# A change to a kernel

A Trainium2 kernel in raw Bass. Each change is traced through the code before it is run; then its result is given, and at the end why.

## The inputs

The reference program's inputs, by name, type and shape:

~~~text
L0_attn_x: float32 [4, 512, 128]
L0_attn_wq: float32 [1024, 128]
L0_attn_bq: float32 [1024]
L0_attn_wk: float32 [1024, 128]
L0_attn_bk: float32 [1024]
L0_attn_wv: float32 [1024, 128]
L0_attn_bv: float32 [1024]
L0_attn_wo: float32 [128, 1024]
L0_attn_bo: float32 [128]
L0_ffn_keys: float32 [16, 128]
L0_ffn_w1: float32 [16, 512, 128]
L0_ffn_b1: float32 [16, 512]
L0_ffn_w2: float32 [16, 128, 512]
L0_ffn_b2: float32 [16, 128]
L0_ffn_rw: float32 [16, 128]
L0_ffn_rb: float32 [16]
L0_c: float32 [4, 128]
L0_wmod: float32 [128, 768]
~~~

## The kernel

This version passes the check below. Parts that the changes do not touch are left out, as marked.

~~~python
import concourse.bass as bass
from concourse import mybir
from contextlib import ExitStack
B, S, E = 4, 512, 128
H, DH = 16, 64
HP = H * DH // 128
TOK = B * S
QT = S // 128
NX, F, TOPK = 16, 512, 4
FT = F // 128
UNITS = HP * B
STEPS = UNITS * QT
WS = 16.0
SCORE_SCALE = DH ** -0.5
EPS = 1e-5
NEG = -1.0e30
LAG = 3
ROUND = float(2 ** 23)
GROUPS = B // 2
ROWS = 2 * S * TOPK
TILES = ROWS // 128 + NX - 1
PT_BLOCKS = 3 * (QT - 1) + QT
# ... lines 23 to 30 stand in the diff
        return ("n", u - 2) if u >= 2 else None
    if i == 2:
        return ("k", u + 2) if u + 2 < UNITS else None
    if hp == 1:
        return ("wo", b - 1, 1) if b else ("bvwo",)
    if hp == 5:
        return ("wo", b, 0)
    if b + 1 < B:
        return {0: None, 2: ("v", b + 1, 0), 3: ("v", b + 1, 1), 4: ("v", b + 1, 2),
                6: ("v", b + 1, 3), 7: ("v", b + 1, 4)}[hp]
# ... lines 41 to 46 stand in the diff
        return ("ln1", b + 1)
    if i == 0 and b and hp in (4, 5):
        return ({4: "ln2", 5: "logit"}[hp], b - 1)
    if i == 1 and b and hp == 6:
        return ("count", b - 1)
    if i == 0 and b == 0 and hp == 4:
        return ("logc",)
    return None
LN_ORDER = [(1, 0), (1, 1), (1, 2), (2, 0), (1, 3), (2, 1), (2, 2), (2, 3)]
LN_AT = {key: n + 1 for n, key in enumerate(LN_ORDER)}
# ... lines 57 to 61 left out
def middle_counts():
# ... lines 63 to 69 left out
    for n, job in enumerate(order):
# ... lines 71 to 73 left out
def adaln_block(nc, x, c_t, wmod, w_qkv, b_qk, bv_t, wo_t, bo_rows, keys_t, rw_t, rb_row, w12, b1_t, b2,
                cos_sin, future, identity, tri, numbers, spare, out):
# ... lines 76 to 80 left out
    JOBS, JOB_AT, JOB_DONE = middle_counts()
    with ExitStack() as ctx:
        def sb(name, shape, dt=f32):
            return ctx.enter_context(nc.sbuf_tensor(name, shape, dt))
        def sem(name):
            return ctx.enter_context(nc.semaphore(name))
# ... lines 87 to 92 left out
        w_hi = sb("w_hi", [128, 3, 1024], f16)
        w_lo = sb("w_lo", [128, 3, 1024], f16)
        wo_sb = sb("wo_sb", [128, HP * E])
        vo = [sb(f"vo{n}", [128, HP, QT, 128]) for n in range(2)]
# ... lines 97 to 100 left out
        def early(cols, dt=f32):
            words = cols if dt == f16 else 2 * cols
            at[0] -= words
            part = fw_flat[:, at[0]:at[0] + words]
            return part if dt == f16 else part.bitcast(dt)
        w_raw = early(3 * 1024)
        future_raw = early(128)
        bv_wide = early(HP * 128).rearrange("p (g e) -> p g e", g=HP)
        wm = early(6 * 128).rearrange("p (m e) -> p m e", m=6)
        silu_b = early(B * 128).rearrange("p (b e) -> p b e", b=B)
        zero = early(2 * E, f16)
# ... lines 112 to 121 stand in the diff
        rope = sb("rope", [128, 2, S])
        bqk = sb("bqk", [128, 2, HP])
        bv_col = sb("bv_col", [128, HP])
        bo_b = sb("bo_b", [128, E])
        c_col = sb("c_col", [128, B])
        c_tmp = sb("c_tmp", [128, B])
        silu_c = sb("silu_c", [128, B])
        mod_t = sb("mod_t", [128, 2, B])
# ... lines 130 to 155 left out
        ones = sb("ones", [128, 128])
        minus = sb("minus", [128, NX])
# ... lines 158 to 160 left out
        ones_h = sb("ones_h", [128, 128], f16)
# ... lines 162 to 180 left out
        part_h = sb("part_h", [2, 128], f16)
# ... lines 182 to 185 left out
        def late(cols, dt=f32):
            words = cols if dt == f32 else cols // 2
            part = vo[0][:, :, :, :].rearrange("p g i d -> p (g i d)")[:, end[0]:end[0] + words]
# ... lines 189 to 198 left out
        y_all = vo[1][:, :, :, :].rearrange("p g i d -> p (g i d)")
# ... lines 200 to 204 left out
        bank = [ctx.enter_context(nc.psum_tensor(f"bank{n}", [128, 512], f32)) for n in range(4)]
        pair = [ctx.enter_context(nc.psum_tensor(f"pair{n}", [128, 2, 512], f32)) for n in range(2)]
        bank += [pair[n // 2][:, n % 2, :] for n in range(4)]
        ld_c, ld_wm, ld_k, ld_b, ld_bv = sem("ld_c"), sem("ld_wm"), sem("ld_k"), sem("ld_b"), sem("ld_bv")
        ld_wv, ld_wqk, ld_wo = sem("ld_wv"), sem("ld_wqk"), sem("ld_wo")
        ld_x = [sem(f"ld_x{b}") for b in range(B)]
        consts, zeroed, cleared, bias_scaled, masks_here = (sem(n) for n in (
            "consts", "zeroed", "cleared", "bias_scaled", "masks_here"))
        silu_e, silu_v, mod_mm, mod_ev, wide_mm, wide_ev = (sem(n) for n in (
            "silu_e", "silu_v", "mod_mm", "mod_ev", "wide_mm", "wide_ev"))
# ... lines 215 to 221 stand in the diff
        score_mm, maxed, exp_done, pt_mm, pt_a, pt_b, pv_mm, o_inv, o_ev = (sem(n) for n in (
            "score_mm", "maxed", "exp_done", "pt_mm", "pt_a", "pt_b", "pv_mm", "o_inv", "o_ev"))
        fw_ld, fw_hi, fw_lo, fw2_ld = sem("fw_ld"), sem("fw_hi"), sem("fw_lo"), sem("fw2_ld")
        half_sum, gated, added = sem("half_sum"), sem("gated"), sem("added")
        tok_norm, tok_scaled, tok_ready, row_hi, row_lo = sem("tok_norm"), sem("tok_scaled"), sem("tok_ready"), sem("row_hi"), sem("row_lo")
        keys_done, shifted, top_exp, w4_ready, taken_ready, slots_ready, owner_ready = (sem(n) for n in (
            "keys_done", "shifted", "top_exp", "w4_ready", "taken_ready", "slots_ready", "owner_ready"))
        b2_hi_done, b2_split, b2_out, b2_here = sem("b2_hi_done"), sem("b2_split"), sem("b2_out"), sem("b2_here")
        scattered = [sem(f"scattered{g}") for g in range(GROUPS)]
        ld_xt = [sem(f"ld_xt{n}") for n in range(XT)]
        up_mm, gelu_done, down_mm, y_ev = (sem(n) for n in (
            "up_mm", "gelu_done", "down_mm", "y_ev"))
        expert_here, meta_here = sem("expert_here"), sem("meta_here")
        ld_meta = [sem(f"ld_meta{n}") for n in range(XT)]
# ... lines 236 to 241 stand in the diff
            return hb[:, b, S:2 * S]
        def rows_of(b):
# ... lines 244 to 250 stand in the diff
            engine.wait_ge(masks_here, 2)
        block = ctx.enter_context(nc.Block())
        @block.sync
        def _(sp):
# ... lines 255 to 269 stand in the diff
            for b in range(1, B):
                load_x(b)
            sp.dma_start(k_t[:, :], keys_t).then_inc(ld_k, 16)
            sp.dma_start(rw_sb[:, :], rw_t).then_inc(ld_k, 16)
            sp.dma_start(rb_sb[:, :], rb_row).then_inc(ld_k, 16)
            sp.dma_start(tri_sb[:, :], tri).then_inc(ld_k, 16)
            sp.dma_start(num[:, :], numbers).then_inc(ld_k, 16)
            sp.dma_start(b1_sb[:, :, :], b1_t).then_inc(ld_k, 16)
# ... lines 278 to 299 left out
            def load_tile(J):
                g, j = divmod(J, TILES)
# ... lines 302 to 323 left out
            for J in range(GROUPS * TILES):
                load_tile(J)
                if J == ADD_UP - 2:
                    sp.wait_ge(mid_free, JOB_DONE[("wo", B - 1, 1)])
# ... lines 328 to 337 left out
        def _(pe):
            mm = nc.tensor.matmul
            def three(dst, a_hi, a_lo, b_hi, b_lo):
                mm(dst, a_hi, b_hi, start=True, stop=False)
                mm(dst, a_hi, b_lo, start=False, stop=False)
                return mm(dst, a_lo, b_hi, start=False, stop=True)
            def take_bank(job):
                n = JOB_AT[job] - 1
                if n:
                    pe.wait_ge(mid_free, JOB_DONE[JOBS[n - 1]])
                else:
                    pe.wait_ge(mod_ev, 1)
            pe.wait_ge(ld_wm, 32)
            pe.wait_ge(silu_v, 1)
            for n in range(2):
                last = mm(bank[0][:, n * B:(n + 1) * B], wm[:, n, :], silu_c[:, :], start=True, stop=True)
            last.then_inc(mod_mm, 1)
            pe.wait_ge(ln_xn, 1)
# ... lines 356 to 373 stand in the diff
                t, part = divmod(k, 2)
# ... lines 375 to 396 stand in the diff
                    project(job[1], "qk".index(kind))
                    return
                take_bank(job)
                if kind == "n":
                    pe.wait_ge(o_inv, job[1] + 1)
                    for i in range(QT):
                        for a in range(2):
                            last = mm(bank[0][a * 64:a * 64 + 64, i * 128:(i + 1) * 128],
                                      row_inv[:, 2 * i + a:2 * i + a + 1].broadcast_to([128, DH]),
                                      ident[:, :], start=True, stop=True)
                elif kind == "ln1":
                    pe.wait_ge(ln_xn, job[1] + 1)
                    for t in range(QT):
                        last = nc.tensor.transpose(bank[0][:, t * 128:(t + 1) * 128], tok_f32[:, t, :], ident[:, :])
# ... lines 411 to 416 stand in the diff
                    pe.wait_ge(ld_wo, 16)
                    for hp in range(HP):
                        last = mm(bank[0][:, 0:E], bv_wide[:, hp, :], wo_sb[:, hp * E:(hp + 1) * E],
                                  start=hp == 0, stop=hp == HP - 1)
                elif kind == "logc":
                    pe.wait_ge(keys_done, 2)
                    mm(bank[0][:, 0:NX], ones[:, :], k_neg[:, :], start=True, stop=False)
                    last = mm(bank[0][:, 0:NX], ones[0:1, :], rb_sb[0:1, :], start=False, stop=True)
                elif kind == "wo":
# ... lines 426 to 428 left out
                    for i in range(QT):
                        toks = slice(i * 128, (i + 1) * 128)
                        for hp in heads:
                            last = mm(bank[0][:, toks], ot[:, hp % 4, toks], wo_sb[:, hp * E:(hp + 1) * E],
                                      start=i == 0 and hp % 4 == 0, stop=hp % 4 == 3, skip_group_check=True)
                elif kind == "ln2":
                    pe.wait_ge(tok_ready, job[1] + 1)
                    for t in range(QT):
                        last = nc.tensor.transpose(bank[0][:, t * 128:(t + 1) * 128], tok_f32[:, t, :], ident[:, :])
                elif kind == "logit":
                    pe.wait_ge(mid_free, JOB_DONE[("ln2", job[1])])
                    for t in range(QT):
                        toks = slice(t * 128, (t + 1) * 128)
                        mm(bank[0][:, t * NX:(t + 1) * NX], h_f32[:, toks], k_w[:, :], start=True, stop=False)
                        last = mm(bank[0][:, t * NX:(t + 1) * NX], mid[:, toks], minus[:, :], start=False, stop=True)
                elif kind == "count":
# ... lines 445 to 448 left out
                    last = mm(every, tri_sb[:, :], part, start=True, stop=False, skip_group_check=True)
                    for t in range(1, QT):
                        last = mm(every[:, t:QT, :], ones_h[:, :], part[:, 0:QT - t, :], start=False, stop=False, skip_group_check=True)
                    if second:
                        for t in range(QT):
                            mm(every, ones_h[:, :], taken[:, 0, t:t + 1, :].broadcast_to([128, QT, NX]),
                               start=False, stop=False, skip_group_check=True)
                        for n in range(2 * QT):
                            last = mm(bank[0][:, QT * NX:(QT + 1) * NX], ones_h[:, :], taken[:, n // QT, n % QT, :],
                                      start=False, stop=n == 2 * QT - 1, skip_group_check=True)
                last.then_inc(mid_ready, 1)
            def scores(u, i):
                g = u * QT + i
                if i == 0:
                    pe.wait_ge(rot_sum, u * 2 + 2)
# ... lines 464 to 472 stand in the diff
                    mm(pair[i % 2][:, a, 0:n], qk[rows, u % 2, 0, i * 128:(i + 1) * 128], qk[rows, u % 2, 1, 0:n],
                       start=True, stop=False, skip_group_check=True)
                for a in range(2):
                    last = mm(pair[i % 2][:, a, n - 128:n], ident_b[:, :], future_b[:, :], start=False, stop=True, skip_group_check=True)
                last.then_inc(score_mm, 1)
            def transposes(g):
                i = g % QT
                for a in range(2):
                    pe.wait_ge(exp_done, g * 2 + a + 1)
                    if g:
                        pe.wait_ge((pt_a, pt_b)[a], g)
                    for j in range(i + 1):
                        last = nc.tensor.transpose(bank[2 + a][:, j * 128:(j + 1) * 128],
                                                   p_sb[i][a][:, j * 128:(j + 1) * 128], ident[:, :])
                    last.then_inc(pt_mm, 1)
            def values(u):
                b, hp = divmod(u, HP)
                pe.wait_ge(pt_a, (u + 1) * QT)
# ... lines 491 to 500 stand in the diff
                                  pt_sb[a][:, 4 * j:3 * j + QT, :], start=j == 0, stop=j == QT - 1, skip_group_check=True)
                last.then_inc(pv_mm, 1)
            for g in range(STEPS + QT):
                u, i = divmod(g, QT)
                if u < UNITS:
                    scores(u, i)
                    if slot_a(u, i):
                        job_on_pe(slot_a(u, i))
# ... lines 509 to 516 left out
            def up(J):
# ... lines 518 to 523 left out
                for f in range(FT):
                    cols = slice(f * 128, (f + 1) * 128)
                    last = three(bank[4 + J % 3][:, cols], w1_now[J % 2][:, 0, cols], w1_now[J % 2][:, 1, cols],
                                 xt[J % XT][:, 0, :], xt[J % XT][:, 1, :])
                last.then_inc(up_mm, 1)
            def down(J):
# ... lines 530 to 534 left out
                dst = bank[2 + J % 2][:, 0:E]
                mm(dst, part_h[:, :], b2_now[J % 4][:, :], start=True, stop=False)
                for f in range(FT):
                    cols = slice(f * 128, (f + 1) * 128)
                    last = mm(dst, g_f32[J % GR][:, cols], w2_now[J % 4][:, cols], start=False, stop=f == FT - 1)
                last.then_inc(down_mm, 1)
            for J in range(GROUPS * TILES + FLAG):
                if J < GROUPS * TILES:
                    up(J)
                if J in TAIL:
                    job_on_pe(TAIL[J])
                if J >= FLAG:
                    down(J - FLAG)
        @block.scalar
        def _(act):
# ... lines 550 to 558 stand in the diff
                else:
                    act.wait_ge(ln_f32, 1)
                A(h_hi(b), h_f32, ACT.Copy).then_inc(ln_hi, 1)
            def unscale(u, m):
                n = 2 * u + m
                if n >= 2:
                    act.wait_ge(rot_sum, n - 1)
                elif n == 0:
                    act.wait_ge(bias_scaled, 1)
                act.wait_ge(mid_ready, JOB_AT[("qk"[m], u)])
                A(raw[m][:, :], bank[0][:, :], ACT.Identity, bias=bqk[:, m, u % HP:u % HP + 1],
                  scale=(-SCORE_SCALE / WS, 1.0 / WS)[m]).then_inc(mid_free, 1)
# ... lines 571 to 599 stand in the diff
                if u:
                    act.wait_ge(pt_mm, 2 * ((u - 1) * QT + i + 1))
                for a in range(2):
                    k = 2 * i + a
                    A(p_sb[i][a][:, 0:n], pair[i % 2][:, a, 0:n], ACT.Exp, bias=row_max[u % 2][:, k:k + 1], scale=-1.0,
                      accum_out=row_sum[u % 2][:, k:k + 1]).then_inc(exp_done, 1)
            def evacuate(g):
                i = g % QT
                act.wait_ge(pt_mm, g * 2 + 1)
                A(pt_sb[0][:, i:4 * i + 1:3, :], bank[2][:, 0:(i + 1) * 128].rearrange("p (j k) -> p j k", k=128), ACT.Copy).then_inc(pt_a, 1)
            def job_on_act(job):
                kind = job[0]
                if kind in ("q", "k"):
                    unscale(job[1], "qk".index(kind))
                elif kind == "n":
                    act.wait_ge(mid_ready, JOB_AT[job])
                    A(ot[:, job[1] % 4, :], bank[0][:, :], ACT.Copy).then_inc(mid_free, 1)
                elif kind == "v":
                    act.wait_ge(mid_ready, JOB_AT[job])
                    dst, src = v_out(job[1], job[2], bank[0][:, :])
                    A(dst, src, ACT.Copy, scale=1.0 / WS).then_inc(mid_free, 1)
                elif kind == "ln2":
                    act.wait_ge(mid_ready, JOB_AT[job])
                    act.wait_ge(ln_lo, min(B, job[1] + 3))
                    A(h_f32, bank[0][:, :], ACT.Copy).then_inc(mid_free, 1)
                    A(mid[:, :], bank[0][:, :], ACT.Square).then_inc(mid_free, 1)
            def row_round(b):
                act.wait_ge(tok_ready, b + 1)
                A(rows_of(b)[:, :, 0:E], tok_f32, ACT.Copy).then_inc(row_hi, 1)
            def top_exps(b):
                act.wait_ge(shifted, b + 1)
                A(w4[:, b, :, :], w4[:, b, :, :], ACT.Exp).then_inc(top_exp, 1)
            def expert_high(e):
# ... lines 633 to 635 left out
                A(fw[:, e, 0, :], stage[:, :], ACT.Copy, scale=WS).then_inc(fw_hi, 1)
            for g in range(STEPS + QT):
                u, i = divmod(g, QT)
                b, hp = divmod(u, HP)
# ... lines 640 to 654 left out
                if b == 0 and hp == 6 and i == 0:
                    act.wait_ge(ld_k, 16 * 7)
                    A(b2_hl[:, 0, :], b2_raw[:, :], ACT.Copy, scale=WS).then_inc(b2_hi_done, 1)
# ... lines 658 to 663 left out
            def gelu(J):
# ... lines 665 to 669 left out
                for f in range(FT):
                    cols = slice(f * 128, (f + 1) * 128)
                    A(g_f32[J % GR][:, cols], bank[4 + J % 3][:, cols], ACT.Gelu, bias=b1_now[J % 3][:, f:f + 1],
                      scale=1.0 / WS).then_inc(gelu_done, 1)
# ... lines 674 to 682 left out
        def _(dve):
# ... lines 684 to 692 left out
            v.memset(ones[:, :], 1.0).then_inc(consts, 1)
            v.memset(half[:, :], -0.5).then_inc(consts, 1)
# ... lines 695 to 699 left out
            step(v.tensor_tensor(silu_c[:, :], c_col[:, :], c_tmp[:, :], ALU.mult))
            v.tensor_copy(silu_b, silu_c[:, :].unsqueeze(2).broadcast_to([128, B, 128])).then_inc(silu_v, 1)
# ... lines 702 to 706 left out
                    v.bn_aggr(mv[:, t, :], stats[:, t, :]).then_inc(dve_own, 1)
                settle(QT)
                v.tensor_scalar_add(var_e[:, :], mv[:, :, 1], EPS).then_inc(ln_var, 1)
            def normalise(ln, b):
                dve.wait_ge(ln_rstd, LN_AT[(ln, b)])
                for t in range(QT):
                    last = v.tensor_scalar(tok_f32[:, t, :], x_tok[:, b * QT + t, :], mv[:, t, 0:1], rstd[:, t:t + 1],
                                           ALU.subtract, ALU.mult)
# ... lines 715 to 724 stand in the diff
            dve.wait_ge(mod_mm, 1)
# ... lines 726 to 737 stand in the diff
                if n >= 2:
                    dve.wait_ge(rot_sum, n - 1)
                dve.wait_ge(mid_free, JOB_DONE[("qk"[m], u)])
                v.memset(waited[:, m:m + 1], 0.0)
                v.stream_shuffle(rot_s[m][:, :], raw[m][:, :], neighbours).then_inc(swapped, 1)
# ... lines 743 to 772 stand in the diff
                                axis=AX.X, op=ALU.min).then_inc(maxed, 1)
            def evacuate(g):
                i = g % QT
                dve.wait_ge(pt_mm, g * 2 + 2)
                v.tensor_copy(pt_sb[1][:, i:4 * i + 1:3, :], bank[3][:, 0:(i + 1) * 128].rearrange("p (j k) -> p j k", k=128)).then_inc(pt_b, 1)
            def invert(u):
                dve.wait_ge(exp_done, u * 8 + 8)
                if u:
                    dve.wait_ge(mid_ready, JOB_AT[("n", u - 1)])
                v.reciprocal(row_inv[:, :], row_sum[u % 2][:, :]).then_inc(o_inv, 1)
            def keep_size(n, part):
                gate, sign = (gate_a, gate_b)[n][:, :, :], mid[:, :].rearrange("p (b e) -> p b e", b=B)
                if part == 0:
                    step(v.tensor_scalar(sign, gate, 0.0, 2.0, ALU.is_ge, ALU.mult))
                elif part == 1:
                    step(v.scalar_tensor_tensor(gate, gate, -1.0, gate, ALU.mult, ALU.max))
                elif part == 2:
                    step(v.tensor_scalar_max(gate, gate, 0.25))
                else:
                    v.scalar_tensor_tensor(gate, sign, -1.0, gate, ALU.add, ALU.mult).then_inc(gates_kept, 1)
            def job_on_dve(job):
                kind = job[0]
                if kind == "n":
                    dve.wait_ge(mid_free, JOB_DONE[job])
                    dve.wait_ge(pv_mm, job[1] + 1)
                    v.tensor_tensor(ot[:, job[1] % 4, :], bank[1][:, :], ot[:, job[1] % 4, :], ALU.mult).then_inc(o_ev, 1)
                elif kind == "ln1":
                    dve.wait_ge(mid_ready, JOB_AT[job])
                    v.tensor_scalar(h_f32, bank[0][:, :], mod_t[:, 1, job[1]:job[1] + 1], mod_t[:, 0, job[1]:job[1] + 1],
                                    ALU.mult, ALU.add).then_inc(mid_free, 1)
                elif kind == "bvwo":
                    dve.wait_ge(mid_ready, JOB_AT[job])
                    v.tensor_tensor(bo_b[:, :], bank[0][:, 0:E], bo_b[:, :], ALU.add).then_inc(mid_free, 1)
                elif kind == "logc":
                    dve.wait_ge(mid_ready, JOB_AT[job])
                    v.tensor_copy(logit_c[:, :], bank[0][:, 0:NX]).then_inc(mid_free, 1)
                elif kind == "wo":
                    b, part = job[1:]
                    dve.wait_ge(mid_ready, JOB_AT[job])
                    src = bank[0][:, :].rearrange("p (i e) -> p i e", i=QT)
                    dst = mid[:, :].rearrange("p (i e) -> p i e", i=QT)
                    if part == 0:
                        if b:
                            dve.wait_ge(added, b)
                        v.tensor_tensor(dst, src, bo_b[:, :].unsqueeze(1).broadcast_to([128, QT, E]), ALU.add).then_inc(mid_free, 1)
                    else:
                        dve.wait_ge(mid_free, JOB_DONE[("wo", b, 0)])
                        v.tensor_tensor(dst, src, dst, ALU.add).then_inc(mid_free, 1)
            def take_logits(b):
                dve.wait_ge(mid_ready, JOB_AT[("logit", b)])
                v.tensor_tensor(logit[:, :, :], bank[0][:, 0:QT * NX].rearrange("p (t x) -> p t x", t=QT),
                                logit_c[:, :].unsqueeze(1).broadcast_to([128, QT, NX]), ALU.add).then_inc(mid_free, 1)
            def choose(b, part):
                each = [128, QT, TOPK, NX]
                if part == 0:
                    dve.wait_ge(mid_free, JOB_DONE[("logit", b)])
# ... lines 829 to 831 left out
                    v.tensor_tensor(w4[:, b, :, :], top[:, :, 0:TOPK], top[:, :, 0:1].broadcast_to([128, QT, TOPK]),
                                    ALU.subtract).then_inc(shifted, 1)
# ... lines 834 to 845 left out
            def weights_of(b, part):
# ... lines 847 to 850 left out
                if part == 0:
# ... lines 852 to 854 left out
                    step(v.tensor_tensor(w4[:, b, :, :], w4[:, b, :, :], w4_sum[:, :].unsqueeze(2).broadcast_to([128, QT, TOPK]),
                                         ALU.mult))
                elif part == 1:
                    dve.wait_ge(row_lo, b + 1)
                    step(v.tensor_tensor(spread[:, :, :, :], hot, w4[:, b, :, :].unsqueeze(3).broadcast_to(each), ALU.mult))
                    step(v.tensor_reduce(rows_of(b)[:, :, 2 * E + 2 * NX:ROW].bitcast(f32),
                                         spread[:, :, :, :].rearrange("p t k x -> p t x k"), axis=AX.X, op=ALU.add))
                else:
                    step(v.tensor_tensor(spread[:, :, :, :], hot, own_row.unsqueeze(3).broadcast_to(each), ALU.mult))
                    step(v.tensor_reduce(back_row[:, :, :], spread[:, :, :, :].rearrange("p t k x -> p t x k"), axis=AX.X, op=ALU.add))
                    v.tensor_copy(rows_of(b)[:, :, 2 * E:2 * E + 2 * NX].bitcast(u32), back_row[:, :, :]).then_inc(w4_ready, 1)
            def ranks(b):
# ... lines 867 to 869 left out
                v.tensor_copy(rank[:, b % 2, :, :], bank[0][:, 0:QT * NX].rearrange("p (t x) -> p t x", t=QT)).then_inc(mid_free, 1)
                dve.wait_ge(mid_free, JOB_DONE[("count", b)])
            def place(g, part):
                grid = tmp[0:1, :, :].rearrange("p a s -> p (a s)")[:, 0:TILES * NX].rearrange("p (j x) -> p j x", j=TILES)
                shape = [1, TILES, NX]
                if part == 0:
                    step(v.tensor_scalar(blocks[:, :], count[:, :], 1.0 / 128, 63.5 / 128, ALU.mult, ALU.add))
                    step(v.tensor_scalar_add(blocks[:, :], blocks[:, :], ROUND))
                    step(v.tensor_scalar_add(blocks[:, :], blocks[:, :], -ROUND))
                elif part == 1:
                    step(v.tensor_tensor_scan(upto[:, :], ones[:, 0:NX], blocks[:, :], 0.0, ALU.mult, ALU.add))
                    step(v.tensor_tensor(first_row[:, :], upto[:, :], blocks[:, :], ALU.subtract))
                    step(v.tensor_scalar(first_row[:, :], first_row[:, :], 128.0, None, ALU.mult))
# ... lines 883 to 889 left out
            def place_rows(g, n, part):
                each = [128, QT, TOPK, NX]
                if part == 0:
                    step(v.tensor_tensor(rank[:, n, :, :], rank[:, n, :, :],
                                         first_row[:, :].unsqueeze(1).broadcast_to([128, QT, NX]), ALU.add))
                    step(v.tensor_tensor(onehot[:, n, :, :, :], onehot[:, n, :, :, :],
                                         rank[:, n, :, :].unsqueeze(2).broadcast_to(each), ALU.mult))
                else:
                    step(v.tensor_reduce(slot_f[:, :, :], onehot[:, n, :, :, :], axis=AX.X, op=ALU.add))
                    v.tensor_copy(slot[:, 2 * g + n, :, :], slot_f[:, :, :]).then_inc(slots_ready, 1)
            def prepare(hp, i):
                if hp == 0 and i == 3:
                    dve.wait_ge(ld_bv, 32)
                    v.tensor_copy(bv_wide, bv_col[:, :].unsqueeze(2).broadcast_to([128, HP, 128])).then_inc(bv_here, 1)
                if hp == 1 and i == 0:
# ... lines 905 to 912 stand in the diff
                    keep_size(1, i)
                if hp == 7 and i == 0:
                    dve.wait_ge(b2_hi_done, 1)
                    v.scalar_tensor_tensor(b2_hl[:, 1, :], b2_raw[:, :], WS, b2_hl[:, 0, :], ALU.mult, ALU.subtract).then_inc(b2_split, 1)
            def follow(b, hp, i):
                at = (hp, i)
                if at == (3, 0):
                    normalise(2, b)
# ... lines 921 to 945 left out
                    place_rows(0, 1, 0)
                else:
                    place_rows(0, 1, 1)
            for g in range(STEPS + QT):
                u, i = divmod(g, QT)
                b, hp = divmod(u, HP)
                if u < UNITS:
                    take_max(u, i)
# ... lines 954 to 959 stand in the diff
                    evacuate(g - LAG)
                if b and u < UNITS and (hp, i) == (2, 3):
                    dve.wait_ge(added, b)
                    statistics(b - 1)
                if i % 2 == 1 and u + 2 < UNITS:
                    rotate(u + 2, i // 2)
                if u >= UNITS:
                    continue
                if i == 2 and u % 2 == 1:
                    e = u // 2
                    dve.wait_ge(fw_hi, e + 1)
                    v.scalar_tensor_tensor(fw[:, e, 1, :], stage[:, :], WS, fw[:, e, 0, :], ALU.mult, ALU.subtract).then_inc(fw_lo, 1)
# ... lines 972 to 986 left out
            def output_rows(J):
# ... lines 988 to 992 left out
                v.tensor_scalar(y_sb[J % YR], bank[2 + J % 2][:, 0:E], gate_now[:, J % YR:J % YR + 1], None,
                                ALU.mult).then_inc(y_ev, 1)
            def add_up(g, n):
# ... lines 996 to 1000 left out
                step(v.tensor_tensor(total, total, gate_b[:, t // QT, :], ALU.mult))
                v.tensor_tensor(x_tok[:, t, :], x_tok[:, t, :], total, ALU.add).then_inc(fin[g], 1)
            experts = {}
            def place_expert(J):
                g, j = divmod(J, TILES)
# ... lines 1006 to 1062 left out
        def _(pool):
# ... lines 1064 to 1069 left out
            def rsqrt(ln, b):
                pool.wait_ge(consts, 2)
                pool.wait_ge(ln_var, LN_AT[(ln, b)])
                g.tensor_tensor(rstd[:, :], var_e[:, :], half[:, :], ALU.pow).then_inc(ln_rstd, 1)
            def rotated(u, m):
                n = 2 * u + m
                pool.wait_ge(swapped, n + 1)
                if u not in SIN_ON_DVE:
                    g.tensor_tensor(rot_s[m][:, :], rot_s[m][:, :], rope[:, 1, :], ALU.mult).then_inc(sin_done, 1)
                g.tensor_tensor(raw[m][:, :], raw[m][:, :], rope[:, 0, :], ALU.mult).then_inc(cos_done, 1)
# ... lines 1080 to 1087 left out
            def tokens_low(b):
                pool.wait_ge(ln_hi, b + 1)
                g.tensor_tensor(h_lo(b), h_f32, h_hi(b), ALU.subtract).then_inc(ln_lo, 1)
            every = [128, QT, E]
            def add_attention(b):
                pool.wait_ge(gates_kept, 1)
                pool.wait_ge(mid_free, JOB_DONE[("wo", b, 1)])
                part = mid[:, :].rearrange("p (t e) -> p t e", t=QT)
                tiles = x_tok[:, b * QT:(b + 1) * QT, :]
                g.tensor_tensor(part, part, gate_a[:, b, :].unsqueeze(1).broadcast_to(every), ALU.mult).then_inc(gated, 1)
# ... lines 1098 to 1104 stand in the diff
                g.tensor_tensor(tok_f32, tok_f32, shift_b[:, b, :].unsqueeze(1).broadcast_to(every), ALU.add).then_inc(tok_ready, 1)
            def rows_low(b):
                pool.wait_ge(row_hi, b + 1)
                g.tensor_tensor(rows_of(b)[:, :, E:2 * E], tok_f32, rows_of(b)[:, :, 0:E], ALU.subtract).then_inc(row_lo, 1)
            def send(group, n, k):
                t = group * 2 * QT + n
                if n == 0 and k == 0:
                    pool.wait_ge(cleared, 32 * GROUPS)
                if k == 0:
                    pool.wait_ge(slots_ready, 2 * group + n // QT + 1)
                    pool.wait_ge(row_lo, 2 * group + n // QT + 1)
                    pool.wait_ge(w4_ready, 2 * group + n // QT + 1)
                b, tile = divmod(t, QT)
                g.indirect_dma_start(out=xg[group], out_offset=bass.IndirectOffsetOnAxis(ap=slot[:, b, tile, k:k + 1], axis=0),
                                     in_=hb_words[:, b, tile * (ROW // 2):(tile + 1) * (ROW // 2)], in_offset=None).then_inc(scattered[group], 16)
            def give(J):
                group = J // TILES
                pool.wait_ge(meta_here, J + 1)
                pool.wait_ge(y_ev, J + 1)
# ... lines 1124 to 1130 stand in the diff
            for u in range(UNITS):
                b, hp = divmod(u, HP)
                for m in range(2):
                    if b + 1 < B and (hp, m) == (0, 0):
                        rsqrt(1, b + 1)
                    if b + 1 < B and (hp, m) == (1, 1):
                        tokens_low(b + 1)
                    if b and (hp, m) == (2, 0):
                        add_attention(b - 1)
# ... lines 1140 to 1162 left out
def kernel(**inputs):
# ... lines 1164 to 1170 left out
    laid = {
        "x": arr("L0_attn_x").reshape(TOK, E),
        "c_t": arr("L0_c").T,
        "wmod": arr("L0_wmod"),
        "w_qkv": np.concatenate([w.T for w in (wq, wk, wv)], axis=1),
        "b_qk": np.stack([v.reshape(HP, 128).T for v in (bq, bk)], axis=1),
# ... lines 1177 to 1187 left out
        "tri": np.triu(np.ones((128, 128), np.float16), 1),
# ... lines 1189 to 1201 left out
    laid["future"] = np.where(key > query, -NEG, 0.0).astype(np.float32)
# ... lines 1203 to 1213 left out
~~~

## The check

Each version is built for the chip and then run in the instruction-level simulator with its race detector on. The run must end, and the outputs must be finite and agree with the reference within bounds. A version can fail by a data race, a semaphore race, a deadlock, NaN or inf, wrong values, a read of memory that it has not written, or a refusal by the build. The simulator fills memory that was never written with NaN and refuses most reads of bytes that still belong to an earlier tile.

## Change 1, to the kernel above

~~~diff
--- before.py
+++ after.py
@@ -23,8 +23,12 @@
 XT, YR, GR = 8, 32, 4
 ROW = 2 * E + 4 * NX
 FLAG = 2
+FIRST_VALUES_A = {(0, 1): 0, (0, 3): 2, (1, 1): 4}
+FIRST_VALUES_B = {(0, 2): 6, (1, 2): 1, (2, 1): 3, (2, 2): 5, (3, 1): 7}
 def slot_a(u, i):
     b, hp = divmod(u, HP)
+    if (u, i) in FIRST_VALUES_A:
+        return ("v", 0, FIRST_VALUES_A[u, i])
     if i == 0:
         return ("q", u + 2) if u + 2 < UNITS else None
     if i == 1:
@@ -41,6 +45,8 @@
     return None
 def slot_b(u, i):
     b, hp = divmod(u, HP)
+    if (u, i) in FIRST_VALUES_B:
+        return ("v", 0, FIRST_VALUES_B[u, i])
     if i == 2 and b + 1 < B and hp in (3, 4, 6):
         return ("v", b + 1, {3: 5, 4: 6, 6: 7}[hp])
     if i == 0 and hp == 1 and b + 1 < B:
@@ -112,10 +118,8 @@
         b2_raw = early(E)[0:NX, :]
         b2_hl = early(2 * E, f16)[0:NX, :].rearrange("x (n e) -> x n e", n=2)
         EARLY_EXPERT = at[0] // (4 * F)
-        gate_a = sb("gate_a", [128, B, E])
-        gate_b = sb("gate_b", [128, B, E])
-        scale_b = sb("scale_b", [128, B, E])
-        shift_b = sb("shift_b", [128, B, E])
+        mods = sb("mods", [128, B, 4, E])
+        gate_a, shift_b, scale_b, gate_b = (mods[:, :, n, :] for n in range(4))
         ident = sb("ident", [128, 128])
         ident_b = sb("ident_b", [128, 128], bf16)
         future_b = sb("future_b", [128, 128], bf16)
@@ -215,7 +219,7 @@
         split_hi, split_lo, dve_own, pool_own = sem("split_hi"), sem("split_lo"), sem("dve_own"), sem("pool_own")
         ln_var, ln_rstd, ln_xn, ln_tr, ln_f32, ln_hi, ln_lo = (sem(n) for n in (
             "ln_var", "ln_rstd", "ln_xn", "ln_tr", "ln_f32", "ln_hi", "ln_lo"))
-        v0_mm, v0_a, v0_v = sem("v0_mm"), sem("v0_a"), sem("v0_v")
+        ld_wqk2, ld_wm2, ld_future, scale_here = sem("ld_wqk2"), sem("ld_wm2"), sem("ld_future"), sem("scale_here")
         bv_here, gates_kept = sem("bv_here"), sem("gates_kept")
         mid_ready, mid_free = sem("mid_ready"), sem("mid_free")
         swapped, sin_done, sin_dve, cos_done, rot_sum = (sem(n) for n in ("swapped", "sin_done", "sin_dve", "cos_done", "rot_sum"))
@@ -236,6 +240,8 @@
         given = [sem(f"given{n}") for n in range(YR)]
         picked = [sem(f"picked{n}") for n in range(2 * QT)]
         fin, stored = [sem(f"fin{g}") for g in range(GROUPS)], sem("stored")
+        w_parts = w_raw.rearrange("p (m e) -> p m e", m=3)
+        QKV_PARTS = [(slice(0, 2), slice(0, 256)), (slice(2, 3), slice(0, 1024)), (slice(0, 2), slice(256, 1024))]
         def h_hi(b):
             return hb[:, b, 0:S]
         def h_lo(b):
@@ -244,7 +250,7 @@
             return hb[:, b, :].rearrange("p (t e) -> p t e", t=QT)
         def early_parts_used(engine):
             engine.wait_ge(cleared, 32 * GROUPS)
-            engine.wait_ge(split_lo, 3)
+            engine.wait_ge(split_lo, 4)
             engine.wait_ge(b2_out, 16)
             engine.wait_ge(wide_mm, 4)
             engine.wait_ge(mid_free, JOB_DONE[("bvwo",)])
@@ -255,15 +261,20 @@
             def load_x(b):
                 sp.dma_start(x_tok[:, b * QT:(b + 1) * QT, :],
                              x[b * S:(b + 1) * S, :].rearrange("(t p) e -> p t e", p=128)).then_inc(ld_x[b], 16)
+            wm_from = wmod.rearrange("p (m e) -> p m e", m=6)
+            w_from = w_qkv.rearrange("p (m e) -> p m e", m=3)
+            w_to = w_raw.rearrange("p (m e) -> p m e", m=3)
             sp.dma_start(c_col[:, :], c_t).then_inc(ld_c, 16)
             load_x(0)
+            sp.dma_start(wm[:, 0:2, :], wm_from[:, 0:2, :]).then_inc(ld_wm, 16)
             sp.dma_start(ident[:, :], identity).then_inc(ld_wm, 16)
-            sp.dma_start(wm, wmod.rearrange("p (m e) -> p m e", m=6)).then_inc(ld_wm, 16)
-            sp.dma_start(w_raw[:, 0:2048], w_qkv[:, 0:2048]).then_inc(ld_wqk, 16)
+            sp.dma_start(w_to[:, 0:2, 0:256], w_from[:, 0:2, 0:256]).then_inc(ld_wqk, 16)
+            sp.dma_start(bqk[:, :, :], b_qk).then_inc(ld_b, 16)
+            sp.dma_start(wm[:, 2:6, :], wm_from[:, 2:6, :]).then_inc(ld_wm2, 16)
             sp.dma_start(rope[:, :, :], cos_sin).then_inc(ld_b, 16)
-            sp.dma_start(bqk[:, :, :], b_qk).then_inc(ld_b, 16)
-            sp.dma_start(w_raw[:, 2048:3072], w_qkv[:, 2048:3072]).then_inc(ld_wv, 16)
-            sp.dma_start(future_raw, future).then_inc(ld_b, 16)
+            sp.dma_start(future_raw, future).then_inc(ld_future, 16)
+            sp.dma_start(w_to[:, 2, :], w_from[:, 2, :]).then_inc(ld_wv, 16)
+            sp.dma_start(w_to[:, 0:2, 256:1024], w_from[:, 0:2, 256:1024]).then_inc(ld_wqk2, 16)
             sp.dma_start(bv_col[:, :], bv_t).then_inc(ld_bv, 16)
             sp.dma_start(bo_b[:, :], bo_rows).then_inc(ld_bv, 16)
             sp.dma_start(wo_sb[:, :], wo_t).then_inc(ld_wo, 16)
@@ -356,18 +367,18 @@
             for t in range(QT):
                 last = nc.tensor.transpose(bank[5][:, t * 128:(t + 1) * 128], tok_f32[:, t, :], ident[:, :])
             last.then_inc(ln_tr, 1)
-            for n, m in enumerate((2, 5, 4, 3)):
-                for b in range(B):
-                    last = mm(bank[1 + n][:, b * E:(b + 1) * E], silu_b[:, b, :], wm[:, m, :], start=True, stop=True)
-                last.then_inc(wide_mm, 1)
+            def spread_mods(b):
+                if b == 0:
+                    pe.wait_ge(ld_wm2, 16)
+                mm(bank[(1, 2, 3, 6)[b]][:, :], silu_b[:, b, :], wm[:, 2:6, :], start=True, stop=True).then_inc(wide_mm, 1)
             def project(u, m):
                 job = ("qk"[m], u)
                 b, hp = divmod(u, HP)
                 take_bank(job)
                 if job == ("q", 0):
                     pe.wait_ge(ln_lo, 1)
-                if u == 0:
-                    pe.wait_ge(split_lo, m + 1)
+                if hp in (0, 2) and b == 0:
+                    pe.wait_ge(split_lo, (1, 3 + m)[hp // 2])
                 cols = slice(hp * 128, hp * 128 + 128)
                 three(bank[0][:, :], w_hi[:, m, cols], w_lo[:, m, cols], h_hi(b), h_lo(b)).then_inc(mid_ready, 1)
             def v_product(b, k, dst):
@@ -375,22 +386,14 @@
                 toks = slice(t * 128, (t + 1) * 128)
                 cols = slice(part * 512, part * 512 + 512)
                 return three(dst, h_hi(b)[:, toks], h_lo(b)[:, toks], w_hi[:, 2, cols], w_lo[:, 2, cols])
-            def first_values(k):
-                if k == 0:
-                    pe.wait_ge(split_lo, 3)
-                if 2 <= k < 6:
-                    pe.wait_ge(wide_ev, k - 1)
-                if k == 1:
-                    pe.wait_ge(ln_f32, 1)
-                if k == 7:
-                    pe.wait_ge(v0_a, 1)
-                v_product(0, k, bank[(7, 5, 1, 2, 3, 4, 6, 7)[k]][:, :]).then_inc(v0_mm, 1)
+            spread_mods(0)
+            spread_mods(1)
             project(0, 0)
             project(0, 1)
-            for k in range(8):
-                first_values(k)
-                if k in (2, 5):
-                    project(1, k // 4)
+            spread_mods(2)
+            spread_mods(3)
+            project(1, 0)
+            project(1, 1)
             def job_on_pe(job):
                 kind = job[0]
                 if kind in ("q", "k"):
@@ -411,6 +414,7 @@
                 elif kind == "v":
                     if job[2] == 0:
                         pe.wait_ge(ln_lo, job[1] + 1)
+                        pe.wait_ge(split_lo, 2)
                     last = v_product(job[1], job[2], bank[0][:, :])
                 elif kind == "bvwo":
                     pe.wait_ge(bv_here, 1)
@@ -464,9 +468,10 @@
                 if g >= 2:
                     pe.wait_ge(exp_done, 2 * g - 2)
                 elif g == 0:
-                    pe.wait_ge(v0_a, 4)
-                    pe.wait_ge(v0_v, 4)
+                    pe.wait_ge(ln_f32, 1)
                     pe.wait_ge(masks_here, 2)
+                else:
+                    pe.wait_ge(wide_ev, 4)
                 n = (i + 1) * 128
                 for a in range(2):
                     rows = slice(a * 64, a * 64 + 64)
@@ -491,10 +496,10 @@
                 pe.wait_ge(pt_b, (u + 1) * QT)
                 if u:
                     pe.wait_ge(o_ev, u)
-                if hp == 0 and b:
+                if hp == 0:
                     pe.wait_ge(mid_free, JOB_DONE[("v", b, 4)])
-                if hp == 4 and b:
-                    pe.wait_ge(mid_free, JOB_DONE[("v", b, 7)])
+                if hp == 4 and b == 0:
+                    pe.wait_ge(mid_free, JOB_DONE[("v", 0, 7)])
                 for j in range(QT):
                     for a in range(2):
                         last = mm(bank[1][a * 64:a * 64 + 64, j * 128:S], vo[b % 2][:, hp, j, a * 64:a * 64 + 64],
@@ -550,9 +555,10 @@
             A = nc.scalar.activation
             act.wait_ge(ld_c, 16)
             A(c_tmp[:, :], c_col[:, :], ACT.Exp, scale=-1.0).then_inc(silu_e, 1)
-            def split_qkv(m):
-                act.wait_ge((ld_wqk, ld_wqk, ld_wv)[m], 16)
-                A(w_hi[:, m, :], w_raw[:, m * 1024:(m + 1) * 1024], ACT.Copy, scale=WS).then_inc(split_hi, 1)
+            def split_qkv(part):
+                act.wait_ge((ld_wqk, ld_wv, ld_wqk2)[part], 16)
+                which, cols = QKV_PARTS[part]
+                A(w_hi[:, which, cols], w_parts[:, which, cols], ACT.Copy, scale=WS).then_inc(split_hi, 1)
             def ln_round(b):
                 if b:
                     act.wait_ge(mid_free, JOB_DONE[("ln1", b)])
@@ -571,29 +577,21 @@
             def v_out(b, k, src):
                 t, part = divmod(k, 2)
                 return vo[b % 2][:, part * 4:part * 4 + 4, t, :], src.rearrange("p (g d) -> p g d", g=4)
+            def keep_mods(b):
+                act.wait_ge(wide_mm, b + 1)
+                A(mods[:, b, :, :], bank[(1, 2, 3, 6)[b]][:, :].rearrange("p (m e) -> p m e", m=4), ACT.Copy).then_inc(wide_ev, 1)
+            split_qkv(0)
             ln_round(0)
-            split_qkv(0)
+            keep_mods(0)
+            unscale(0, 0)
+            unscale(0, 1)
+            keep_mods(1)
             split_qkv(1)
-            unscale(0, 0)
+            keep_mods(2)
+            unscale(1, 0)
+            keep_mods(3)
             split_qkv(2)
-            unscale(0, 1)
-            act.wait_ge(wide_mm, 2)
-            for n, gate in enumerate((gate_a, gate_b)):
-                A(gate[:, :, :], bank[1 + n][:, :].rearrange("p (b e) -> p b e", b=B), ACT.Copy).then_inc(wide_ev, 1)
-            def first_values(k):
-                act.wait_ge(v0_mm, k + 1)
-                dst, src = v_out(0, k, bank[(7, 5, 1, 2, 3, 4, 6, 7)[k]][:, :])
-                A(dst, src, ACT.Copy, scale=1.0 / WS).then_inc(v0_a, 1)
-            act.wait_ge(consts, 1)
-            act.wait_ge(wide_mm, 4)
-            A(scale_b[:, :, :], bank[3][:, :].rearrange("p (b e) -> p b e", b=B), ACT.Identity, bias=ones[:, 0:1]).then_inc(wide_ev, 1)
-            A(shift_b[:, :, :], bank[4][:, :].rearrange("p (b e) -> p b e", b=B), ACT.Copy).then_inc(wide_ev, 1)
-            first_values(0)
-            first_values(2)
-            unscale(1, 0)
-            first_values(4)
             unscale(1, 1)
-            first_values(6)
             def exps(u, i):
                 n = (i + 1) * 128
                 act.wait_ge(maxed, u * QT + i + 1)
@@ -715,10 +713,15 @@
                 last.then_inc((ln_xn, tok_norm)[ln - 1], 1)
             def modulate(b, src):
                 v.tensor_scalar(h_f32, src, mod_t[:, 1, b:b + 1], mod_t[:, 0, b:b + 1], ALU.mult, ALU.add).then_inc(ln_f32, 1)
-            def qkv_low(m):
-                dve.wait_ge(split_hi, m + 1)
-                v.scalar_tensor_tensor(w_lo[:, m, :], w_raw[:, m * 1024:(m + 1) * 1024], WS, w_hi[:, m, :],
-                                       ALU.mult, ALU.subtract).then_inc(split_lo, 1)
+            def qkv_low(part):
+                dve.wait_ge(split_hi, part + 1)
+                which, cols = QKV_PARTS[part]
+                for m in range(which.start, which.stop):
+                    last = v.scalar_tensor_tensor(w_lo[:, m, cols], w_parts[:, m, cols], WS, w_hi[:, m, cols], ALU.mult, ALU.subtract)
+                    if part == 2:
+                        last.then_inc(split_lo, 1)
+                if part < 2:
+                    last.then_inc(split_lo, 1)
             dve.wait_ge(ld_x[0], 16)
             statistics(0)
             normalise(1, 0)
@@ -726,12 +729,11 @@
             v.tensor_copy(mod_t[:, :, :], bank[0][:, 0:2 * B].rearrange("p (m b) -> p m b", m=2)).then_inc(mod_ev, 1)
             dve.wait_ge(mod_ev, 1)
             step(v.tensor_scalar_add(mod_t[:, 1, :], mod_t[:, 1, :], 1.0))
+            qkv_low(0)
             dve.wait_ge(ln_tr, 1)
             modulate(0, bank[5][:, :])
-            qkv_low(0)
             dve.wait_ge(ln_hi, 1)
             v.tensor_tensor(h_lo(0), h_f32, h_hi(0), ALU.subtract).then_inc(ln_lo, 1)
-            qkv_low(1)
             neighbours = [p ^ 1 for p in range(32)]
             def rotate(u, m):
                 n = 2 * u + m
@@ -743,30 +745,14 @@
                 if u in SIN_ON_DVE:
                     dve.wait_ge(swapped, n + 1)
                     v.tensor_tensor(rot_s[m][:, :], rot_s[m][:, :], rope[:, 1, :], ALU.mult).then_inc(sin_dve, 1)
-            def v_out(b, k, src):
-                t, part = divmod(k, 2)
-                return vo[b % 2][:, part * 4:part * 4 + 4, t, :], src.rearrange("p (g d) -> p g d", g=4)
-            def first_values(k):
-                dve.wait_ge(v0_mm, k + 1)
-                dst, src = v_out(0, k, bank[(7, 5, 1, 2, 3, 4, 6, 7)[k]][:, :])
-                v.tensor_scalar(dst, src, 1.0 / WS, None, ALU.mult).then_inc(v0_v, 1)
-            dve.wait_ge(ld_wm, 32)
-            dve.wait_ge(ld_b, 48)
+            dve.wait_ge(ld_b, 32)
             v.tensor_scalar(bqk[:, 0, :], bqk[:, 0, :], -SCORE_SCALE, None, ALU.mult).then_inc(bias_scaled, 1)
+            v.tensor_copy(ident_b[:, :], ident[:, :]).then_inc(masks_here, 1)
+            dve.wait_ge(ld_future, 16)
+            v.tensor_copy(future_b[:, :], future_raw).then_inc(masks_here, 1)
             rotate(0, 0)
-            qkv_low(2)
             rotate(0, 1)
-            first_values(1)
-            first_values(3)
-            v.tensor_copy(ident_b[:, :], ident[:, :]).then_inc(masks_here, 1)
-            v.tensor_copy(future_b[:, :], future_raw).then_inc(masks_here, 1)
-            rotate(1, 0)
-            first_values(5)
-            rotate(1, 1)
-            first_values(7)
-            v.memset(minus[:, :], -1.0).then_inc(consts, 1)
-            v.memset(ones_h[:, :], 1.0).then_inc(consts, 1)
-            v.memset(part_h[:, :], 1.0 / WS).then_inc(consts, 1)
+            qkv_low(1)
             def take_max(u, i):
                 dve.wait_ge(score_mm, u * QT + i + 1)
                 v.tensor_reduce(row_max[u % 2][:, 2 * i:2 * i + 2], pair[i % 2][:, :, 0:(i + 1) * 128],
@@ -905,8 +891,12 @@
                     dve.wait_ge(ld_k, 16 * 7)
                     v.scalar_tensor_tensor(k_w[:, :], k_t[:, :], 2.0, rw_sb[:, :], ALU.mult, ALU.add).then_inc(keys_done, 1)
                     v.scalar_tensor_tensor(k_neg[:, :], k_t[:, :], -1.0, k_t[:, :], ALU.mult, ALU.mult).then_inc(keys_done, 1)
-                if hp == 2 and i == 0:
+                if hp == 1 and i == 2:
                     dve.wait_ge(wide_ev, 4)
+                    v.tensor_scalar_add(scale_b, scale_b, 1.0).then_inc(scale_here, 1)
+                    v.memset(minus[:, :], -1.0).then_inc(consts, 1)
+                    v.memset(ones_h[:, :], 1.0).then_inc(consts, 1)
+                    v.memset(part_h[:, :], 1.0 / WS).then_inc(consts, 1)
                 if hp in (2, 3) and i % 2 == 0:
                     keep_size(0, (hp - 2) * 2 + i // 2)
                 if hp == 4:
@@ -954,6 +944,10 @@
                 job = slot_a(u, i) if u < UNITS else ("n", UNITS - 2) if i == 1 else None
                 if job:
                     job_on_dve(job)
+                if u == 0 and i == 0:
+                    rotate(1, 0)
+                    rotate(1, 1)
+                    qkv_low(2)
                 if i == 2 and u:
                     invert(u - 1)
                 if 0 <= g - LAG < STEPS:
@@ -1098,7 +1092,7 @@
                 pool.wait_ge(gated, b + 1)
                 g.tensor_tensor(tiles, tiles, part, ALU.add).then_inc(added, 1)
             def scale_tokens(b):
-                pool.wait_ge(wide_ev, 4)
+                pool.wait_ge(scale_here, 1)
                 pool.wait_ge(tok_norm, b + 1)
                 g.tensor_tensor(tok_f32, tok_f32, scale_b[:, b, :].unsqueeze(1).broadcast_to(every), ALU.mult).then_inc(tok_scaled, 1)
                 pool.wait_ge(tok_scaled, b + 1)
@@ -1124,7 +1118,7 @@
                 g.indirect_dma_start(out=yk[group], out_offset=bass.IndirectOffsetOnAxis(ap=row_now[:, J % YR:J % YR + 1], axis=0),
                                      in_=y_sb[J % YR], in_offset=None).then_inc(given[J % YR], 16)
             rsqrt(1, 0)
-            pool.wait_ge(ld_b, 48)
+            pool.wait_ge(ld_b, 32)
             for u in range(2):
                 for m in range(2):
                     rotated(u, m)
~~~

### Trace

1. The diff, in order:
   - Job tables: eight v jobs for b=0 go through bank 0.
   - `mods` [128,B,4,E] replaces four tensors.
   - Semaphores: `v0_*` leave; `ld_wqk2`, `ld_wm2`, `ld_future`, `scale_here` arrive.
   - `QKV_PARTS` gives three column pieces; `early_parts_used` wants `split_lo` 4.
   - Sync: loads split and reordered.
   - PE: `spread_mods` into banks 1, 2, 3, 6; new waits in `project`, v jobs, `scores`, `values`.
   - ACT: `keep_mods`, `split_qkv` by part, new prologue order.
   - DVE: `qkv_low` by part, masks earlier, `rotate(1,*)` and `qkv_low(2)` moved into step 0, constants at (1,2).
   - Pool: `ld_b` 32 and `scale_here`.

2. Load counts. `ld_wm` gets 16 from `wm[:, 0:2, :]` and 16 from `ident`; PE waits 32. `ld_b` gets 16 from `bqk` and 16 from `rope`; the waits are 32. `ld_wm2`, `ld_future`, `ld_wqk`, `ld_wv` and `ld_wqk2` each have one DMA and a wait of 16. Every wait is for the full total, which the Trainium skill (DMA page) requires before data counts as landed.

3. DVE lost `dve.wait_ge(ld_wm, 32)`, yet copies `ident`. Can it read early? It earlier passed `dve.wait_ge(mod_mm, 1)`, and PE increments `mod_mm` only after `pe.wait_ge(ld_wm, 32)`. The load is ordered through PE.

4. Modulation order. The old pairs were bank 1 = m 2 (gate_a), m 5 (gate_b), m 4 (scale), m 3 (shift). The new matmul streams `wm[:, 2:6, :]`, so columns are m 2, 3, 4, 5, and the names are `gate_a, shift_b, scale_b, gate_b`. They match. The output is 512 fp32, one bank. A flat output with a 3-D moving operand also stands in `values`, where both sides count the same elements. `silu_b` is written by the copy that increments `silu_v`, awaited by PE.

5. The +1 on scale moved from the ACT bias to `v.tensor_scalar_add(scale_b, scale_b, 1.0).then_inc(scale_here, 1)` after `wide_ev` 4. Pool waits `scale_here` 1 before reading scale, and that carries `wide_ev` 4 for shift too. `keep_size` starts at (2,0), after the DVE wait at (1,2). Of `mods` it touches the gate slices only, bytes disjoint from scale.

6. Weight pieces. Part 0 covers q,k columns 0:256, so units 0 and 1. Part 1 is all of v; part 2 is q,k columns 256:1024. `split_lo` becomes 1, 2, then 3 (m=0) and 4 (m=1). `project(0,m)` waits `(1, 3 + m)[0]` = 1. Unit 1 reads columns 128:256 without a new wait, covered by the same value. Unit 2 waits 3 and 4. Later hp values come after. v job 0 waits 2. While part 2 is being written, units 0 and 1 read other columns: disjoint. The overlay of the early region waits 4, after the final reader of `w_raw`.

7. Prologue cycle check.
   - PE: spread 0, spread 1, q0 (needs `ln_lo` 1, `split_lo` 1), k0 (needs q0 freed), spread 2, spread 3, q1, k1.
   - ACT: split 0, ln_round 0, keep 0, unscale q0, k0, keep 1, split 1, keep 2, unscale q1 (`rot_sum` 1), keep 3, split 2, unscale k1 (`rot_sum` 2).
   - DVE: `qkv_low(0)` needs `split_hi` 1, the first split; modulate; `ln_hi`; h_lo; bias; masks; rotate q0; rotate k0; `qkv_low(1)` needs `split_hi` 2.

   Each `rot_sum` comes from Pool after rotate q0 and k0, neither of which needs unit 1. `split_hi` 2 precedes ACT's stop at unscale q1. No cycle.

8. Step 0. PE `scores(0,0)` needs `rot_sum` 2, `ln_f32` 1 and masks 2, all produced before the loops. DVE runs `take_max(0,0)`, then nothing for ("q",2), then rotate q1 (needs `rot_sum` 1 and q1 freed), rotate k1, `qkv_low(2)` with `split_hi` 3. PE's ("q",2) waits `split_lo` 3, which this supplies. ACT's unscale of q2 has n=4 and waits `rot_sum` 3, from rotate q1. DVE's rotate of unit 2 comes at i=1 and needs q2 freed, possible by then. The new block directly follows the job call, before any later DVE work. Pool's two-unit prologue gets `swapped` 3 and 4 here.

9. PSUM reuse. `scores(0,0)` writes pair 0 = banks 4, 5; bank 5's DVE read ended at `ln_f32` 1. `scores(0,1)` writes banks 6, 7 and takes the `else`: `wide_ev` 4, so `keep_mods(3)` has left bank 6. For g≥2 the `exp_done` wait follows in PE order. Could transposes touch banks 2, 3 or values bank 1 before that? The exact call steps (lines 509 to 516) are left out, but LAG 3 in the evacuation puts them behind scores; values also need four `pt_a`.

10. The v jobs. Do the table keys displace anything? (0,1), (1,1) had `n` only for u≥2, (0,3) gave None, and the B keys meet no slot_b entry (its i=2 entries have hp 3, 4, 6; i=1 has hp 6 with b). Order: v0, v6, v2, v4, v1, v3, v5, v7. Even jobs fill heads 0 to 3, ending with v4 at g=5. `values(0)` waits v4's completion. The DVE evacuates unit 0's last step at g=6 and `values(0)` needs `pt_b` 4, so the wait does not precede v4 in PE order. Odd jobs end with v7 at g=13, before `values(4)`, which waits for it.

11. The wait dropped for b≥1 at hp 4: v(b,7) is placed at (6,2) and v(b,4) at (7,3) of the previous group, so waiting for v(b,4) at hp 0 covers 7 as well. Evacuation of a v job is ACT's generic branch, scale 1/WS, into `vo[0]`. The ACT calls for slot_b jobs stand in left-out lines; slot_b already carried v jobs.

12. Raw buffers. `unscale(1,0)` overwrites `raw[0]` after `rot_sum` 1, and `unscale(1,1)` overwrites `raw[1]` after 2: same distance as later units. `rotate(1,m)` waits `rot_sum` 1 and 2. The first write into `qk` slot 1 meets no reader.

13. Constants. `minus`, `ones_h` and `part_h` are now set at (1,2). First uses are `logit` and `count` of b=0, in group 1, and `down` at the tail. `ones` and `half` keep the first two increments, so Pool's `consts` 2 is unchanged. ACT no longer reads `ones`. Any other wait on `consts` is in left-out lines.

14. Weighing. No printed line gives a fault. The riskiest new access is `spread_mods(3)` in bank 6 beside `scores(0,1)`, closed by `pe.wait_ge(wide_ev, 4)`; next is the step-0 dependence of q2 on `qkv_low(2)`, closed by its place right after the first maximum. The residual risk is in unseen job-call lines. The forecast is a pass.

Verdict before the run: it passes the check (chance of passing: 83 in 100).

### Result

The version passed the check. It also gave the right result on a Trainium2 chip.

## Why change 1 passed

A near version failed with a semaphore race:

~~~text
SemaphoreRace: Activation (I-5909) waits for semaphore $106 ld_wqk >= 16, which can be met by SP (I-56) (incremented it to 16) and also by SP (I-62) (incremented it to 32): on hardware the wait may pass after either.
~~~

From that version to this one:

~~~diff
--- before.py
+++ after.py
@@ -220,5 +220,5 @@
         ln_var, ln_rstd, ln_xn, ln_tr, ln_f32, ln_hi, ln_lo = (sem(n) for n in (
             "ln_var", "ln_rstd", "ln_xn", "ln_tr", "ln_f32", "ln_hi", "ln_lo"))
-        ld_wm2, ld_future, scale_here = sem("ld_wm2"), sem("ld_future"), sem("scale_here")
+        ld_wqk2, ld_wm2, ld_future, scale_here = sem("ld_wqk2"), sem("ld_wm2"), sem("ld_future"), sem("scale_here")
         bv_here, gates_kept = sem("bv_here"), sem("gates_kept")
         mid_ready, mid_free = sem("mid_ready"), sem("mid_free")
@@ -275,5 +275,5 @@
             sp.dma_start(future_raw, future).then_inc(ld_future, 16)
             sp.dma_start(w_to[:, 2, :], w_from[:, 2, :]).then_inc(ld_wv, 16)
-            sp.dma_start(w_to[:, 0:2, 256:1024], w_from[:, 0:2, 256:1024]).then_inc(ld_wqk, 16)
+            sp.dma_start(w_to[:, 0:2, 256:1024], w_from[:, 0:2, 256:1024]).then_inc(ld_wqk2, 16)
             sp.dma_start(bv_col[:, :], bv_t).then_inc(ld_bv, 16)
             sp.dma_start(bo_b[:, :], bo_rows).then_inc(ld_bv, 16)
@@ -379,5 +379,5 @@
                     pe.wait_ge(ln_lo, 1)
                 if hp in (0, 2) and b == 0:
-                    pe.wait_ge(split_lo, (1, 3)[hp // 2])
+                    pe.wait_ge(split_lo, (1, 3 + m)[hp // 2])
                 cols = slice(hp * 128, hp * 128 + 128)
                 three(bank[0][:, :], w_hi[:, m, cols], w_lo[:, m, cols], h_hi(b), h_lo(b)).then_inc(mid_ready, 1)
@@ -557,5 +557,5 @@
             A(c_tmp[:, :], c_col[:, :], ACT.Exp, scale=-1.0).then_inc(silu_e, 1)
             def split_qkv(part):
-                act.wait_ge((ld_wqk, ld_wv, ld_wqk)[part], (16, 16, 32)[part])
+                act.wait_ge((ld_wqk, ld_wv, ld_wqk2)[part], 16)
                 which, cols = QKV_PARTS[part]
                 A(w_hi[:, which, cols], w_parts[:, which, cols], ACT.Copy, scale=WS).then_inc(split_hi, 1)
~~~

The easy break is in the q,k weight load, now two DMAs: columns 0:256 first, columns 256:1024 later. ACT reads each piece after one wait, `act.wait_ge((ld_wqk, ld_wv, ld_wqk2)[part], 16)`. Each of these semaphores has one DMA adding 16, so a value of 16 can come only from that piece.

The near version put both DMAs on `ld_wqk` and waited for 16 and 32. The message says the Activation wait for 16 "can be met by SP (I-56)" and "also by SP (I-62)". These are likely the 0:256 and the 256:1024 loads. The rule comes from the message and from the Trainium skill's DMA page: engines finish independently, so increments of two DMAs in flight can mix, and 16 need not mean that the first has landed. ACT could then split bytes of `w_raw` that had not arrived; that outcome is not run. Nothing made SP hold back the second load until the first wait had passed or the first load had completed.

Other groups such as `ld_wm` and `ld_b` do share a semaphore, but the printed waits on them ask for the full 32. On the compute side, DVE's increments of `split_lo` reach 1, 2, 3 and 4, and `(1, 3 + m)[hp // 2]` makes each matmul of unit 2 wait for its own half. Bank 6 is guarded by `pe.wait_ge(wide_ev, 4)` before `scores(0,1)`.

The trace in hindsight. The forecast was right. Step 2 decided it: one DMA and a wait of 16 for `ld_wqk` and `ld_wqk2`, and the full 32 where two loads share. It did not name the shared-semaphore variant as the risk; step 14 ranked bank 6 and `qkv_low(2)` first. Steps 9, 11 and 13 left doubts on left-out lines: the calls of transposes and values, the ACT calls for `slot_b` jobs, and other waits on `consts`. The simulator pass, with its race detector on, settles these for the checker, and the chip run gave the right result.

To carry over. When one load is split into several DMAs that are waited for separately, check that every partial wait has a semaphore of its own, or that each later DMA on a shared one is ordered after that wait or after the completion of the DMAs it counts; otherwise a shared one supports only a wait for the full total of the DMAs in flight.
